# A change to a kernel

A Trainium2 kernel in raw Bass. Each change is traced through the code before it is run; then its result is given, and at the end why.

## The inputs

From the reference program:

~~~python
kernel_name = 'mk_decoder_postln_d2_seqx_r8_f33d34'
~~~

The reference program's inputs, by name, type and shape:

~~~text
x: float32 [128, 64, 128]
ctx_1024: float32 [128, 64, 128]
pos_BxS2: int32 [128, 64]
mask_Bx1xSxS2_ff1: float32 [128, 1, 64, 64]
L0_attn_input_norm_w: float32 [128]
L0_attn_ffn_norm_w: float32 [128]
L0_attn_in_proj_W: float32 [128, 512]
L0_attn_conv_W: float32 [4, 1, 256]
L0_attn_conv_b: float32 [256]
L0_attn_dt_W: float32 [256, 256]
L0_attn_dt_b: float32 [256]
L0_attn_B_W: float32 [256, 64]
L0_attn_C_W: float32 [256, 64]
L0_attn_A_log: float32 [64]
L0_attn_out_proj_W: float32 [256, 128]
L0_attn_gate_W: float32 [128, 256]
L0_attn_up_W: float32 [128, 256]
L0_attn_down_W: float32 [256, 128]
L0_xattn_w_q: float32 [128, 128]
L0_xattn_b_q: float32 [128]
L0_xattn_w_k: float32 [128, 128]
L0_xattn_b_k: float32 [128]
L0_xattn_w_v: float32 [128, 128]
L0_xattn_b_v: float32 [128]
L0_xattn_w_o: float32 [128, 128]
L0_xattn_b_o: float32 [128]
L0_ffn_norm1_w: float32 [128]
L0_ffn_norm2_w: float32 [128]
L0_ffn_wq: float32 [128, 128]
L0_ffn_wk: float32 [128, 128]
L0_ffn_wv: float32 [128, 128]
L0_ffn_wo: float32 [128, 128]
L0_ffn_router_w: float32 [128, 8]
L0_ffn_sh_gate: float32 [128, 256]
L0_ffn_sh_up: float32 [128, 256]
L0_ffn_sh_down: float32 [256, 128]
L0_ffn_e_gate: float32 [8, 128, 256]
L0_ffn_e_up: float32 [8, 128, 256]
L0_ffn_e_down: float32 [8, 256, 128]
L1_attn_Wq: float32 [128, 1024]
L1_attn_Wk: float32 [128, 256]
L1_attn_Wv: float32 [128, 256]
L1_attn_Wo: float32 [1024, 128]
L1_xattn_wq_w: float32 [128, 128]
L1_xattn_wq_b: float32 [128]
L1_xattn_wk_w: float32 [128, 128]
L1_xattn_wk_b: float32 [128]
L1_xattn_wv_w: float32 [128, 128]
L1_xattn_wv_b: float32 [128]
L1_xattn_wo_w: float32 [128, 128]
L1_xattn_wo_b: float32 [128]
L1_ffn_in_proj_w: float32 [4, 384, 128]
L1_ffn_in_proj_b: float32 [4, 384]
L1_ffn_out_proj_w: float32 [4, 128, 128]
L1_ffn_out_proj_b: float32 [4, 128]
L1_ffn_ln1_w: float32 [4, 128]
L1_ffn_ln1_b: float32 [4, 128]
L1_ffn_lin1_w: float32 [4, 512, 128]
L1_ffn_lin1_b: float32 [4, 512]
L1_ffn_lin2_w: float32 [4, 128, 512]
L1_ffn_lin2_b: float32 [4, 128]
L1_ffn_ln2_w: float32 [4, 128]
L1_ffn_ln2_b: float32 [4, 128]
L1_ffn_gate_w: float32 [4, 128]
L1_ffn_gate_b: float32 [4]
~~~

## The kernel

This version passes the check below. Parts that the changes do not touch are left out, as marked.

~~~python
from contextlib import ExitStack
import numpy as np
import concourse.bass as bass
from concourse import mybir
F32 = mybir.dt.float32
BF16 = mybir.dt.bfloat16
I32 = mybir.dt.int32
ACT = mybir.ActivationFunctionType
ALU = mybir.AluOpType
AX = mybir.AxisListType
B, S, D = 128, 64, 128
TILES = B * S // 128
# ... lines 13 to 16 left out
    def __init__(self, sem, per, unit=1):
        self.sem, self.per, self.unit = sem, per, unit
    def at(self, i, k=None):
        v = i * (self.per * self.unit) + ((self.per if k is None else k) * self.unit + 1)
        return max(v, 1) if isinstance(v, int) else v
# ... lines 22 to 26 left out
    def at(self, i, u):
        v = (i - u) * (16 // len(self.sems) * self.per) + (16 * self.per + 1)
        return max(v, 1) if isinstance(v, int) else v
# ... lines 30 to 42 left out
        sem = self.nc.alloc_semaphore(name=f"{self.name}_{name}")
# ... lines 44 to 66 left out
def attention8(nc, sems, ps, name, x_in, x_out, w, ctx=None, pre_norm=False, qkv_bias=False, rope=None,
               causal=False, mask=None, tail="ln", plan=None):
    QUADS = SLOTS // 4 if plan else TILES // 2
# ... lines 70 to 72 left out
    with ExitStack() as mem:
# ... lines 74 to 161 left out
        xT_ready = st.counter("xT_ready", 2 if has_ctx else 1)
# ... lines 163 to 211 left out
        with nc.Block() as block:
# ... lines 213 to 298 left out
            def _(pe):
# ... lines 300 to 319 left out
                def project_qk(i, u):
                    pe.wait_ge(xT_ready.sem, xT_ready.at(i))
# ... lines 322 to 332 left out
                def project_v(i, u):
                    pe.wait_ge(v_ready.sem, v_ready.at(i - 1))
                    ahead = min(i + 3, QUADS - 1) if isinstance(i, int) else i + 3
                    if rope:
                        pe.wait_ge(qs_taken.sem, qs_taken.at(ahead))
                    else:
                        pe.wait_ge(qk_taken.sem, qk_taken.at(ahead))
# ... lines 340 to 430 left out
            def _(act):
# ... lines 432 to 437 left out
                def take_x(i, u):
                    act.wait_ge(xT_done.sem, xT_done.at(i))
                    act.wait_ge(v_done.sem, v_done.at(i - 4))
                    if has_ctx:
                        nc.scalar.copy(xT[:], lead_ps[:, 0:256]).then_inc(xT_ready.sem, 1)
                    kv = lead_ps[:, 256:512] if has_ctx else lead_ps[:, 0:256]
                    nc.scalar.activation(kvT[:, u], kv.rearrange("p (b a k) -> p b a k", b=4, a=1).to_broadcast(
                        [128, 4, 2, 64]), ACT.Identity, scale=norm_w[:, 0:1] if pre_norm else 1.0).then_inc(xT_ready.sem, 1)
                def take_qk(i, u):
# ... lines 447 to 458 left out
                    elif qkv_bias:
# ... lines 460 to 670 left out
                        dve.wait_ge(shifted.sem, shifted.at(i - 1))
                        nc.vector.tensor_reduce(top[:], src, AX.X, ALU.min).then_inc(top_ready.sem, 1)
                        return
                    if not rope:
                        softmax_top(i)
                    dve.wait_ge(top_ready.sem, top_ready.at(i))
                    nc.vector.tensor_tensor(dst, src, top[:].rearrange("p (c a) -> p c a", a=1).to_broadcast([128, 32, 64]),
                                            ALU.subtract).then_inc(shifted.sem, 1)
                def sums(i, u):
                    dve.wait_ge(exp_done.sem, exp_done.at(i))
                    nc.vector.reduce_sum(total[:], p[:, u].rearrange("p (c k) -> p c k", k=64), AX.X).then_inc(
                        summed.sem, 1)
                    dve.wait_ge(p_ready.sem, p_ready.at(i - 1))
                    dve.wait_ge(summed.sem, summed.at(i))
                    nc.vector.reciprocal(rec[:], total[:]).then_inc(rec_ready.sem, 1)
                def finish(i, u):
                    dve.wait_ge(y_done.sem, y_done.at(i))
                    if qkv_bias:
                        dve.wait_ge(biased.sem, biased.at(i))
                    else:
                        dve.wait_ge(xr_loaded.of(u), xr_loaded.at(i, u))
                    if tail != "none":
                        dve.wait_ge(scaled.sem, scaled.at(i - 1))
                    proj = Y_ps.rearrange("p (t d) -> p t d", t=2)
                    if tail == "none":
                        dve.wait_ge(y_stored.of(u), y_stored.at(i - 4, u))
                        nc.vector.tensor_tensor(y[:, u], proj, xr[:, u], ALU.add).then_inc(res_taken.sem, 1)
                        return
                    nc.vector.tensor_tensor(res[:], proj, xr[:, u], ALU.add).then_inc(res_taken.sem, 1)
                    dve.wait_ge(res_taken.sem, res_taken.at(i))
                    for t in range(2):
                        nc.vector.bn_stats(stats[:, t], res[:, t]).then_inc(tailed.sem, 1)
                    dve.wait_ge(tailed.sem, tailed.at(i, 2))
                    nc.vector.tensor_copy(seen[:, 0:1], stats[:, 0, 0:1])
                    for t in range(2):
                        nc.vector.bn_aggr(mv[:, t], stats[:, t]).then_inc(tailed.sem, 1)
                def period(j, u):
                    one, two, three = (u + 1) % 4, (u + 2) % 4, (u + 3) % 4
                    if rope and live(j + 2):
                        add_turned(j + 2, two)
                    if pre_norm and live(j + 5):
                        square_means(j + 5, one)
                    if mask is not None and live(j + 1):
                        mask_scores(j + 1, one)
                    if mask is not None and live(j - 2):
                        finish(j - 2, two)
                    if mask is not None and live(j + 1):
                        mark_dead(j + 1, one)
                    if not rope and mask is None and live(j - 2):
                        finish(j - 2, two)
                    if rope and live(j - 2):
                        finish(j - 2, two)
                    if mask is not None and live(j + 1):
                        softmax_shift(j + 1, one)
                    if live(j):
                        sums(j, u)
                    if rope and live(j + 3):
                        times_cos(j + 3, three)
                    if rope and live(j + 1):
                        softmax_top(j + 1)
                    if rope and live(j + 3):
                        rotate(j + 3, three)
                    if mask is None and live(j + 1):
                        softmax_shift(j + 1, one)
                set_constants()
                dve.wait_ge(w_loaded.sem, w_loaded.at(0))
                dve.wait_ge(consts_set.sem, consts_set.at(0))
                for j in range(FIRST, LO):
                    period(j, j % 4)
                with looped(nc, dve, LO // 4, HI // 4) as r:
                    for u in range(4):
                        period(4 * r + u, u)
                for j in range(HI, LAST + 1):
                    period(j, j % 4)
def mamba(nc, sems, ps, dram, x_in, x_out):
    CHUNKS, T, E, N = TILES // 4, 64, 256, 64
# ... lines 747 to 752 stand in the diff
    NORM_EPS = 1e-5
    x_rows = x_in.rearrange("t p d -> (t p) d")
    out_rows = x_out.rearrange("t p d -> (t p) d")
    with ExitStack() as mem:
        st = Stage(nc, sems, mem, "mb")
        ident = st.sb("ident", [128, 128])
        norm_w = st.sb("norm_w", [128, 1])
        w_in = st.sb("w_in", [128, 4, 128])
        w_conv = st.sb("w_conv", [128, 4, E])
        conv_b = st.sb("conv_b", [128, 2])
        w_dt = st.sb("w_dt", [128, 2, E])
        dt_b = st.sb("dt_b", [128, 2])
        w_bc = st.sb("w_bc", [128, 2, 2 * N])
        w_c2 = st.sb("w_c2", [128, 2, 128])
        w_out = st.sb("w_out", [128, 2, 128])
        a_neg = st.sb("a_neg", [128, 1])
        sel_f = st.sb("sel_f", [128, 2, 128])
        sel = st.sb("sel", [128, 2, 128], BF16)
        own_b = st.sb("own_b", [128, 4, N])
        x = st.sb("x", [128, 4, 128])
        xn = st.sb("xn", [128, 4, 128])
        xT = st.sb("xT", [128, 8, 67])
        xT_tok = st.sb("xT_tok", [128, 4, 128])
        raw = st.sb("raw", [128, 2048])
        xz = st.sb("xz", [128, 2, 2048])
        cn = st.sb("cn", [128, 2, 512])
        ex = st.sb("ex", [128, 1024])
        lp = st.sb("lp", [128, 1024])
        du = st.sb("du", [128, 2, 1024])
        bc_tok = st.sb("bc_tok", [128, 2 * N])
        cb_prod = st.sb("cb_prod", [128, N])
        cb = st.sb("cb", [128, 1])
        cbu = st.sb("cbu", [128, 4, E])
        tm = st.sb("tm", [128, 3 * E])
        rest = st.sb("rest", [128, 3 * E])
        pc = st.sb("pc", [128, 2, 3, 3 * E], BF16)
        ur = st.sb("ur", [128, 2, 16, E], BF16)
        bl = st.sb("bl", [128, 2, 16, 4 * N], BF16)
        cz = st.sb("cz", [128, 2, 4, 16 * 32])
        dA = st.sb("dA", [128, RING, 1024])
        m = st.sb("m", [128, RING, 1024])
        ys = st.sb("ys", [128, E])
        yzT = st.sb("yzT", [128, 2, 128])
        x_res = st.sb("x_res", [128, 2, 128])
        y = st.sb("y", [128, 2, 128])
        msq = st.sb("msq", [128, 4])
        nrstd = st.sb("nrstd", [128, 4])
        half_neg = st.sb("half_neg", [128, 4])
        loads = [(norm_w[:], dram["mb_norm_w"]), (w_in[:], dram["mb_in"]),
                 (w_conv[:].rearrange("p k e -> p (k e)"), bcast_rows(dram["mb_conv_rows"])),
                 (conv_b[:], dram["mb_conv_b"]), (w_dt[:], dram["mb_dt"]), (dt_b[:], dram["mb_dt_b"]),
                 (w_bc[:], dram["mb_bc"]), (w_c2[:], dram["mb_c2"]), (w_out[:], dram["mb_out"]),
                 (a_neg[:], dram["mb_a_log"]), (sel_f[:], dram["mb_sel"]), (own_b[:], dram["mb_own"])]
        w_loaded = st.dma_signal("w_loaded", len(loads))
        ident_loaded = st.dma_signal("ident_loaded")
        x_loaded = st.dma_signal("x_loaded", 4)
        res_loaded = st.slot_signal("res_loaded")
        y_stored = st.slot_signal("y_stored")
        pieces_loaded = st.slot_signal("pieces_loaded", PIECE_DMAS)
        set_pool = st.counter("set_pool", 2)
        zeroed = st.counter("zeroed", 3)
        passed = st.counter("passed")
        sp_passed = st.counter("sp_passed")
        set_act = st.counter("set_act", 3)
        set_dve = st.counter("set_dve", 5)
        normed = st.counter("normed", 4)
        nrstd_ready = st.counter("nrstd_ready", 2)
        scaled = st.counter("scaled")
        xT_done = st.counter("xT_done")
        xT_ready = st.counter("xT_ready", 2)
        conv_done = st.counter("conv_done", 2)
        conv_taken = st.counter("conv_taken", 2)
        gates_done = st.counter("gates_done", 2)
        gates_taken = st.counter("gates_taken", 2)
        tanh_x = st.counter("tanh_x", 2)
        tanh_z = st.counter("tanh_z", 2)
# ... lines 829 to 874 left out
        def before(sig, i, t, parts=1):
# ... lines 876 to 888 left out
        with nc.Block() as block:
# ... lines 890 to 959 left out
            def _(pe):
# ... lines 961 to 1015 left out
                def conv_tap(i, f, n):
                    half, k = n // 4, n % 4
                    if n == 0:
                        pe.wait_ge(xT_ready.sem, xT_ready.at(i))
# ... lines 1020 to 1024 left out
                def gates(i, j):
                    if j == 2:
                        pe.wait_ge(gates_taken.sem, gates_taken.at(i, 1))
                    n = j % 2
                    mm = by_quarters(ps[:, PJ, 256 * n:256 * n + 256], xT_tok[:, j],
                                     w_in[:, 2:4].rearrange("p m e -> p (m e)"), True, True)
                    if n == 1:
                        mm.then_inc(gates_done.sem, 1)
# ... lines 1033 to 1035 left out
                        pe.wait_ge(x_ready.sem, x_ready.at(i, f + 1))
                    if e == 1 and n == 0:
                        pe.wait_ge(dtp_taken.sem, dtp_taken.at(i, 1))
                    mm = by_quarters(ps[:, PJ, 256 * half:256 * half + 256], w_dt[:, f, 128 * e:128 * e + 128],
                                     xz[:, u, 512 * f + 256 * half:512 * f + 256 * half + 256], f == 0, f == 1)
                    if n == 3:
                        mm.then_inc(dtp_done.sem, 1)
                def project_c(i, u, n):
                    half, f = n // 2, n % 2
                    if n == 0:
                        pe.wait_ge(x_ready.sem, x_ready.at(i))
                    mm = by_quarters(ps[:, PJ, 256 * half:256 * half + 256], w_c2[:, f],
                                     xz[:, u, 512 * f + 256 * half:512 * f + 256 * half + 256], f == 0, f == 1)
                    if n == 3:
                        mm.then_inc(c_proj.sem, 1)
                def turn_u(i, j):
                    pe.wait_ge(lp_step.sem, lp_step.at(i))
                    for v in range(2):
                        for f in range(2):
                            mm = nc.tensor.transpose(ps[:, PJ, E * v + 128 * f:E * v + 128 * f + 128],
                                                     du[:, 1 - v, 512 * f + 128 * j:512 * f + 128 * j + 128], ident[:])
                    mm.then_inc(ut_done.sem, 1)
                def project_bc(i, u, j):
                    pe.wait_ge(ut_taken.sem, ut_taken.at(4 * i + j))
                    for f in range(2):
                        mm = by_quarters(ps[:, PJ, 0:2 * N], xc(u, f, j), w_bc[:, f], f == 0, f == 1)
                    mm.then_inc(bc_done.sem, 1)
                def turn_y(i, u, j):
                    pe.wait_ge(yz_ready.sem, yz_ready.at(4 * i + j))
                    for f in range(2):
                        mm = nc.tensor.transpose(ps[:, PJ, 128 * f:128 * f + 128], ys[:, 128 * f:128 * f + 128], ident[:])
                    mm.then_inc(yzT_done.sem, 1)
                def project_out(i, j):
                    pe.wait_ge(yzT_ready.sem, yzT_ready.at(4 * i + j))
                    for f in range(2):
                        mm = by_quarters(ps[:, PJ, 0:128], yzT[:, f], w_out[:, f], f == 0, f == 1)
                    mm.then_inc(out_done.sem, 1)
                def first():
                    pe.wait_ge(ident_loaded.sem, ident_loaded.at(0))
                    for i in range(2):
                        if i == 1:
                            pe.wait_ge(cn_ready.sem, cn_ready.at(0))
                        turn(i)
                        if i == 0:
                            pe.wait_ge(w_loaded.sem, w_loaded.at(0))
                            pe.wait_ge(set_act.sem, set_act.at(0))
                            pe.wait_ge(set_dve.sem, set_dve.at(0))
                        for f in range(2):
                            if f == 1:
                                pe.wait_ge(conv_taken.sem, conv_taken.at(i, 1))
                            for n in range(8):
                                conv_tap(i, f, n)
                        pe.wait_ge(conv_taken.sem, conv_taken.at(i))
                        if i == 0:
                            for e in range(2):
                                for n in range(4):
                                    project_dt(0, 0, e, n)
                            pe.wait_ge(dtp_taken.sem, dtp_taken.at(0))
                        for j in range(4):
                            gates(i, j)
                        pe.wait_ge(gates_taken.sem, gates_taken.at(i))
                        if i == 0:
                            for n in range(4):
                                project_c(0, 0, n)
                    turn_u(0, 0)
                    project_bc(0, 0, 0)
                    pe.wait_ge(bc_taken.sem, bc_taken.at(0))
                    turn_u(0, 1)
                    project_bc(0, 0, 1)
                    products((0, 1), (0, 0), 0)
                    products((0, 2), (0, 1), 0)
                    pe.wait_ge(bc_taken.sem, bc_taken.at(1))
                    for e in range(2):
                        for n in range(4):
                            project_dt(1, 1, e, n)
                def side(i, u, j, tl, lead, trail):
# ... lines 1112 to 1118 stand in the diff
                            pe.wait_ge(cn_ready.sem, cn_ready.at(i + 1))
                        elif j >= 2 and lead >= 2:
                            pe.wait_ge(conv_taken.sem, conv_taken.at(i + 2, j - 1))
                        else:
                            pe.wait_ge(y_ready.sem, y_ready.at(k - 2))
                        if j < 2:
# ... lines 1125 to 1131 stand in the diff
                            project_bc(i + 1, 1 - u, j - 2)
                    if tl == 4 and behind:
                        if ahead:
                            pe.wait_ge(bc_taken.sem, bc_taken.at(k + 2))
                        else:
                            pe.wait_ge(y_ready.sem, y_ready.at(k - 2))
                        if j == 0:
                            turn_y(i - 1, 1 - u, 3)
                        else:
                            turn_y(i, u, j - 1)
                    if tl == 6 and behind:
                        if j == 0:
                            project_out(i - 1, 3)
                        else:
                            project_out(i, j - 1)
                    if tl == 8:
                        if behind:
                            pe.wait_ge(y_ready.sem, y_ready.at(k - 1))
                        else:
                            pe.wait_ge(bc_taken.sem, bc_taken.at(k + 2))
                    if j == 0:
# ... lines 1153 to 1169 stand in the diff
                        if lead >= 2 and tl >= 8:
                            conv_tap(i + 2, 0, tl - 8)
                    elif lead >= 2 and tl >= 8:
                        if j == 2:
                            conv_tap(i + 2, 1, tl - 8)
                        else:
                            project_dt(i + 2, u, (tl - 8) // 4, (tl - 8) % 4)
                def chunk(i, u, lead, trail):
                    for t in range(T):
                        if 1 <= t < T - 1:
                            add_decayed(i, u, t)
                        if t >= 2:
                            contract(i, t - 1)
                        elif t == 0 and trail:
                            contract(i - 1, T - 1)
                        side(i, u, t // 16, t % 16, lead, trail)
                        dt = (i, t + 3) if t + 3 < T else (i + 1, t + 3 - T) if lead and t + 3 > T else None
                        if t < T - 2:
                            products(dt, (i, t + 1) if t else None, u)
                        else:
                            products(dt, (i + 1, t + 2 - T) if lead else None, 1 - u)
                def last():
                    contract(CHUNKS - 1, T - 1)
                    pe.wait_ge(y_ready.sem, y_ready.at(4 * CHUNKS - 2))
                    turn_y(CHUNKS - 1, (CHUNKS - 1) % 2, 3)
                    project_out(CHUNKS - 1, 3)
                loop(pe, chunk, first, last)
            @block.scalar
            def _(act):
                def decay(i, t):
                    act.wait_ge(dt_done.sem, dt_done.at(i, t))
                    act.wait_ge(md_ready.sem, before(md_ready, i, t))
                    nc.scalar.activation(dA[:, t % RING].rearrange("p (g n) -> p g n", g=2), ps[:, DT:DT + 2, :], ACT.Exp, scale=a_neg[:, 0:1]).then_inc(
                        dA_ready.sem, 1)
                def norm(i, j):
                    act.wait_ge(x_loaded.sem, x_loaded.at(i))
                    act.wait_ge(nrstd_ready.sem, nrstd_ready.at(i - 1, 1))
                    act.wait_ge(xT_done.sem, xT_done.at(i - 1))
                    nc.scalar.activation(xn[:, j], x[:, j], ACT.Square, accum_out=msq[:, j:j + 1]).then_inc(
                        normed.sem, 1)
                def take_turn(i):
                    act.wait_ge(xT_done.sem, xT_done.at(i))
                    act.wait_ge(conv_done.sem, conv_done.at(i - 1))
                    act.wait_ge(gates_done.sem, gates_done.at(i - 1))
                    nc.scalar.activation(xT_tok[:].rearrange("p j t -> p (j t)"), ps[:, PJ, :], ACT.Identity,
                                         scale=norm_w[:, 0:1]).then_inc(xT_ready.sem, 1)
                    nc.scalar.activation(xT[:, :, 1:65].rearrange("p b (j l) -> p j b l", j=4),
                                         ps[:, PJ, :].rearrange("p (j b l) -> p j b l", j=4, b=8), ACT.Identity,
                                         scale=norm_w[:, 0:1]).then_inc(xT_ready.sem, 1)
                def take_conv(i, f):
                    act.wait_ge(conv_done.sem, conv_done.at(i, f + 1))
                    act.wait_ge(x_ready.sem, x_ready.at(i - 1, f + 1))
                    nc.scalar.activation(raw[:, 512 * f:512 * f + 512].rearrange("p (j b l) -> p b j l", j=4, b=8),
                                         ps[:, PJ, :].rearrange("p (b j l) -> p b j l", b=8, j=4), ACT.Identity,
                                         bias=conv_b[:, f:f + 1], scale=0.5).then_inc(conv_taken.sem, 1)
                def take_gates(i, half):
                    act.wait_ge(gates_done.sem, gates_done.at(i, half + 1))
                    act.wait_ge(z_ready.sem, z_ready.at(i - 1, half + 1))
                    nc.scalar.activation(raw[:, 1024 + 512 * half:1536 + 512 * half], ps[:, PJ, :], ACT.Identity,
                                         scale=0.5).then_inc(gates_taken.sem, 1)
                def tanh_of_x(i, u, f):
                    act.wait_ge(conv_taken.sem, conv_taken.at(i, f + 1))
                    act.wait_ge(bc_done.sem, bc_done.at(4 * (i - 2) + 3))
                    cols = slice(512 * f, 512 * f + 512)
                    nc.scalar.activation(xz[:, u, cols], raw[:, cols], ACT.Tanh).then_inc(tanh_x.sem, 1)
                def tanh_of_z(i, u, half):
                    act.wait_ge(gates_taken.sem, gates_taken.at(i, half + 1))
                    act.wait_ge(yz_ready.sem, yz_ready.at(4 * (i - 2) + 3))
                    cols = slice(1024 + 512 * half, 1536 + 512 * half)
                    nc.scalar.activation(xz[:, u, cols], raw[:, cols], ACT.Tanh).then_inc(tanh_z.sem, 1)
                def take_c(i, u):
                    act.wait_ge(c_proj.sem, c_proj.at(i))
                    act.wait_ge(cz_ready.sem, cz_ready.at(4 * (i - 2) + 3))
                    nc.scalar.copy(cn[:, u], ps[:, PJ, :]).then_inc(cn_ready.sem, 1)
                def take_dt(i, e):
                    act.wait_ge(dtp_done.sem, dtp_done.at(i, e + 1))
                    act.wait_ge(lp_step.sem, lp_step.at(i - 1))
# ... lines 1247 to 1251 left out
                    act.wait_ge(rest_ready.sem, rest_ready.at(k - 1))
                    act.wait_ge(cbu_ready.sem, cbu_ready.at(k - 1))
                    nc.scalar.copy(tm[:, 0:2 * E], ps[:, PJ, :]).then_inc(ut_taken.sem, 1)
                def take_bc(i, j):
                    k = 4 * i + j
                    act.wait_ge(bc_done.sem, bc_done.at(k))
                    act.wait_ge(own_ready.sem, own_ready.at(k - 1))
                    act.wait_ge(cb_step.sem, cb_step.at(k - 1))
                    nc.scalar.copy(bc_tok[:], ps[:, PJ, 0:2 * N]).then_inc(bc_taken.sem, 1)
                def round_hi(i, j):
                    k = 4 * i + j
                    act.wait_ge(own_ready.sem, own_ready.at(k))
                    act.wait_ge(ut_taken.sem, ut_taken.at(k))
                    act.wait_ge(pieces_loaded.of(j % 2), pieces_loaded.at(k - 2, j % 2))
                    nc.scalar.copy(pc[:, j % 2, 0], tm[:]).then_inc(hi_ready.sem, 1)
                def round_mid(i, j):
                    act.wait_ge(rest_ready.sem, rest_ready.at(4 * i + j))
                    nc.scalar.copy(pc[:, j % 2, 1], rest[:]).then_inc(mid_ready.sem, 1)
                def lay_c(i, u, j):
                    k = 4 * i + j
                    act.wait_ge(cn_ready.sem, cn_ready.at(i))
                    if j >= 2:
                        act.wait_ge(y_summed.sem, y_summed.at(i, 16 * (j - 2) + 15))
                    else:
                        act.wait_ge(y_summed.sem, y_summed.at(i - 1, 16 * (j + 2) + 15))
                    for b2 in range(2):
                        p = slice(64 * b2, 64 * b2 + 64)
                        src = cn[p, u, 128 * j:128 * j + 128].rearrange("p (r b l) -> p r b l", r=4, b=2)[:, :, b2]
                        dst = diagonal_columns(cz[p, j % 2], 16 * b2)
                        nc.scalar.copy(dst, src).then_inc(cz_ready.sem, 1)
                def take_y(i, j):
                    act.wait_ge(y_summed.sem, y_summed.at(i, 16 * j + 15))
                    act.wait_ge(yzT_done.sem, yzT_done.at(4 * i + j - 1))
                    nc.scalar.copy(ys[:], ps[:, YB, 0:E]).then_inc(y_taken.sem, 1)
                def take_turned(i, j):
                    act.wait_ge(yzT_done.sem, yzT_done.at(4 * i + j))
                    act.wait_ge(out_done.sem, out_done.at(4 * i + j - 1))
                    nc.scalar.copy(yzT[:].rearrange("p f t -> p (f t)"), ps[:, PJ, 0:E]).then_inc(yzT_ready.sem, 1)
                def first():
                    for j in range(4):
                        norm(0, j)
                    act.wait_ge(w_loaded.sem, w_loaded.at(0))
                    nc.scalar.copy(sel[:], sel_f[:]).then_inc(set_act.sem, 1)
                    nc.scalar.activation(a_neg[:], a_neg[:], ACT.Exp).then_inc(set_act.sem, 1)
                    nc.scalar.activation(conv_b[:], conv_b[:], ACT.Identity, scale=0.5).then_inc(set_act.sem, 1)
                    act.wait_ge(set_pool.sem, set_pool.at(0))
                    act.wait_ge(set_act.sem, set_act.at(0))
                    for i in range(2):
                        take_turn(i)
                        if i == 0:
                            for j in range(4):
                                norm(1, j)
                        for f in range(2):
                            take_conv(i, f)
                            tanh_of_x(i, i, f)
                        if i == 0:
                            for e in range(2):
                                take_dt(0, e)
                        for half in range(2):
                            take_gates(i, half)
                        if i == 0:
                            take_c(0, 0)
                            for half in range(2):
                                tanh_of_z(0, 0, half)
                    act.wait_ge(zeroed.sem, zeroed.at(0))
                    lay_c(0, 0, 0)
                    for j in range(2):
                        take_u(0, j)
                        take_bc(0, j)
                        round_hi(0, j)
                        round_mid(0, j)
                    decay(0, 1)
                    decay(0, 2)
                    for e in range(2):
                        take_dt(1, e)
                    for j in range(4):
                        norm(2, j)
# ... lines 1329 to 1334 stand in the diff
                            decay(i + 1, t + 3 - T)
                        behind = j > 0 or trail
                        if j == 1 and tl == 0 and lead:
                            take_c(i + 1, 1 - u)
                        if tl == 0 and behind:
                            if j == 0:
                                take_y(i - 1, 3)
                            else:
# ... lines 1343 to 1351 stand in the diff
                            elif tl == 7:
                                round_mid(ip, jp)
                        if tl == 4 and behind:
                            if j == 0:
                                take_turned(i - 1, 3)
                            else:
                                take_turned(i, j - 1)
                        if tl == 9:
                            if j < 3:
                                lay_c(i, u, j + 1)
                            elif lead:
                                lay_c(i + 1, 1 - u, 0)
# ... lines 1364 to 1373 stand in the diff
                            tanh_of_x(i + 2, u, j - 2)
                        if j == 3 and lead >= 2 and tl in (11, 15):
                            take_dt(i + 2, (tl - 11) // 4)
                        if j == 3 and lead >= 3 and tl in (6, 8, 10, 12):
                            norm(i + 3, tl // 2 - 3)
                def last():
                    take_y(CHUNKS - 1, 3)
                    take_turned(CHUNKS - 1, 3)
                loop(act, chunk, first, last)
            @block.gpsimd
            def _(pool):
                def norm_scale(i):
                    pool.wait_ge(normed.sem, normed.at(i))
                    pool.sem_inc(passed.sem, 1)
                    nc.gpsimd.tensor_scalar(nrstd[:], msq[:], 1.0 / D, NORM_EPS, ALU.mult, ALU.add).then_inc(
                        nrstd_ready.sem, 1)
                    pool.wait_ge(nrstd_ready.sem, nrstd_ready.at(i, 1))
                    nc.gpsimd.tensor_tensor(nrstd[:], nrstd[:], half_neg[:], ALU.pow).then_inc(nrstd_ready.sem, 1)
                def scale(i):
                    pool.wait_ge(nrstd_ready.sem, nrstd_ready.at(i))
                    pool.wait_ge(xT_done.sem, xT_done.at(i - 1))
                    pool.sem_inc(passed.sem, 1)
                    for j in range(4):
                        ins = nc.gpsimd.tensor_scalar(xn[:, j], x[:, j], nrstd[:, j:j + 1], None, ALU.mult)
                    ins.then_inc(scaled.sem, 1)
                def gate_x(i, u, f):
                    pool.wait_ge(tanh_x.sem, tanh_x.at(i, f + 1))
                    cols = slice(512 * f, 512 * f + 512)
                    nc.gpsimd.tensor_tensor(xz[:, u, cols], xz[:, u, cols], raw[:, cols], ALU.mult).then_inc(x_scaled.sem, 1)
                    pool.wait_ge(x_scaled.sem, x_scaled.at(i, f + 1))
                    nc.gpsimd.tensor_tensor(xz[:, u, cols], xz[:, u, cols], raw[:, cols], ALU.add).then_inc(x_ready.sem, 1)
                def gate_z(i, u, half):
                    pool.wait_ge(tanh_z.sem, tanh_z.at(i, half + 1))
                    cols = slice(1024 + 512 * half, 1536 + 512 * half)
                    nc.gpsimd.tensor_tensor(xz[:, u, cols], xz[:, u, cols], raw[:, cols], ALU.mult).then_inc(z_scaled.sem, 1)
                    pool.wait_ge(z_scaled.sem, z_scaled.at(i, half + 1))
                    nc.gpsimd.tensor_tensor(xz[:, u, cols], xz[:, u, cols], raw[:, cols], ALU.add).then_inc(z_ready.sem, 1)
                def step_size(i, u, first, last):
                    for h, n in STEPS[first:last]:
                        cols = slice(512 * h, 512 * h + 512)
                        e, p, d = ex[:, cols], lp[:, cols], du[:, 0, cols]
                        if n == 1:
                            pool.wait_ge(dtp_taken.sem, dtp_taken.at(i, h + 1))
                        else:
                            pool.wait_ge(lp_step.sem, lp_step.at(i, STEPS.index((h, n - 1)) + 1))
                        if n == 10:
                            pool.wait_ge(ut_done.sem, ut_done.at(4 * (i - 1) + 3))
                        if n in (3, 5, 7, 9):
                            ins = nc.gpsimd.tensor_tensor(p, p, e, ALU.mult)
                        elif n == 11:
                            pool.wait_ge(x_ready.sem, x_ready.at(i, h + 1))
                            ins = nc.gpsimd.tensor_tensor(du[:, 1, cols], d, xz[:, u, cols], ALU.mult)
                        else:
                            pool.sem_inc(passed.sem, 1)
                            if n == 1:
                                ins = nc.gpsimd.tensor_scalar(e, e, 0.11, None, ALU.min)
                            elif n == 2:
                                ins = nc.gpsimd.tensor_scalar(p, e, LOG1P[4], LOG1P[3], ALU.mult, ALU.add)
                            elif n == 10:
                                ins = nc.gpsimd.tensor_scalar(d, p, 1e-3, 0.1, ALU.max, ALU.min)
                            else:
                                ins = nc.gpsimd.tensor_scalar(p, p, 1.0, LOG1P[4 - n // 2], ALU.mult, ALU.add)
                        ins.then_inc(lp_step.sem, 1)
                def own_rows(i, j):
                    k = 4 * i + j
                    pool.wait_ge(bc_taken.sem, bc_taken.at(k))
                    pool.wait_ge(hi_ready.sem, hi_ready.at(k - 1))
                    nc.gpsimd.tensor_tensor(tm[:, 2 * E:3 * E].rearrange("p (c n) -> p c n", c=4), own_b[:],
                                            bc_tok[:, 0:N].rearrange("p (a n) -> p a n", a=1).to_broadcast([128, 4, N]),
                                            ALU.mult).then_inc(own_ready.sem, 1)
                    pool.wait_ge(cb_ready.sem, cb_ready.at(k - 1))
                    nc.gpsimd.tensor_tensor(cb_prod[:], bc_tok[:, 0:N], bc_tok[:, N:2 * N], ALU.mult).then_inc(
                        cb_step.sem, 1)
                def direct(i, j):
                    k = 4 * i + j
                    pool.wait_ge(ut_taken.sem, ut_taken.at(k))
# ... lines 1450 to 1487 left out
                def chunk(i, u, lead, trail):
                    for t in range(T):
# ... lines 1490 to 1497 left out
                        if j < 2 or lead:
# ... lines 1499 to 1501 left out
                            elif tl == 6:
                                split_rest(ip, jp)
                            elif tl == 8:
                                split_lo(ip, jp)
                            elif tl == 12:
                                direct(ip, jp)
                        if j == 0 and lead:
                            if tl in (4, 7):
                                gate_z(i + 1, 1 - u, tl // 3 - 1)
                            elif tl == 0:
                                step_size(i + 1, 1 - u, 4, 6)
                            elif tl in (5, 9, 10, 11, 13, 14, 15):
# ... lines 1514 to 1529 left out
            def _(dve):
# ... lines 1531 to 1537 left out
                def first_steps():
                    for n in range(1, 12):
                        for h in range(2):
# ... lines 1541 to 1549 left out
                            elif n in (3, 5, 7, 9):
                                ins = nc.vector.tensor_tensor(p, p, e, ALU.mult)
                            elif n in (4, 6, 8):
                                ins = nc.vector.tensor_scalar(p, p, LOG1P[4 - n // 2], None, ALU.add)
                            elif n == 10:
                                ins = nc.vector.tensor_scalar(d, p, 1e-3, 0.1, ALU.max, ALU.min)
                            elif n == 11:
# ... lines 1557 to 1627 left out
                def chunk(i, u, lead, trail):
                    for t in range(1, T):
# ... lines 1630 to 1639 left out
                        if tl == 11:
                            if j < 2:
                                weigh_bc(i, j + 2)
                            elif lead:
# ... lines 1644 to 1959 left out
def moe_sort(nc, sems, ps, dram, kept, x_in, xn_out):
# ... lines 1961 to 1963 left out
    hT, gates, rows, tokens, expert = kept
    with ExitStack() as mem:
# ... lines 1966 to 1970 left out
        before = st.sb("before", [128, 128])
# ... lines 1972 to 2022 left out
        with nc.Block() as block:
# ... lines 2024 to 2115 left out
            def _(dve):
# ... lines 2117 to 2174 left out
                step(nc.vector.reciprocal(gates[:, 0], m1[:]))
                step(nc.vector.tensor_tensor(gates[:, 1], m2[:], gates[:, 0], ALU.mult))
# ... lines 2177 to 2215 left out
def moe_experts(nc, sems, ps, dram, kept, xn_in, y_out):
# ... lines 2217 to 2219 left out
    with ExitStack() as mem:
# ... lines 2221 to 2237 left out
        xT_ready = st.counter("xT_ready")
# ... lines 2239 to 2244 left out
        with nc.Block() as block:
# ... lines 2246 to 2275 left out
            def _(pe):
                def turn(i):
                    pe.wait_ge(fetched[i % DEEP], 64 * (i // DEEP + 1))
                    pe.wait_ge(xT_ready.sem, xT_ready.at(i - 1))
# ... lines 2280 to 2282 left out
                def gate_up(i, f):
                    pe.wait_ge(xT_ready.sem, xT_ready.at(i))
# ... lines 2285 to 2312 left out
            def _(act):
                for dst, src in loads:
                    act.dma_start(dst, src).then_inc(w_loaded.sem, 16)
                def take(i):
                    act.wait_ge(xT_done.sem, xT_done.at(i))
                    act.wait_ge(gu_done.sem, gu_done.at(i - 2))
                    nc.scalar.activation(tT[:, i % 2], ps[:, 6, :], ACT.Identity, scale=norm_w[:, 0:1]).then_inc(
                        xT_ready.sem, 1)
# ... lines 2321 to 2350 left out
def moe_join(nc, sems, ps, dram, kept, x_skip, x_in, y_in, x_out):
    CHUNKS, DEEP = TILES // 4, 3
    hT, gates, rows, _, _ = kept
    y_rows = y_in.rearrange("t p d -> (t p) d")
    with ExitStack() as mem:
# ... lines 2356 to 2389 left out
        with nc.Block() as block:
# ... lines 2391 to 2465 left out
            def _(dve):
# ... lines 2467 to 2480 left out
                def add_parts(i):
                    dve.wait_ge(fetched[i % DEEP], 128 * (i // DEEP + 1))
                    dve.wait_ge(summed.sem, summed.at(i))
                    for r in range(2):
                        for t in range(4):
                            n = 4 * i + t
                            ins = nc.vector.scalar_tensor_tensor(acc[:, i % 2, t], part[:, i % DEEP, r, t],
                                                                 gates[:, r, n:n + 1], acc[:, i % 2, t], ALU.mult, ALU.add)
# ... lines 2489 to 2516 left out
def sparse_moe(nc, sems, ps, dram, x_skip, x_in, x_out):
    normed = nc.dram_tensor("moe_normed", (TILES, 128, D), F32, kind="Internal").ap()
    made = nc.dram_tensor("moe_made", (MOE_TILES, 128, D), F32, kind="Internal").ap()
    with ExitStack() as mem:
        kept = (mem.enter_context(nc.sbuf_tensor("moe_hT", [128, TILES // 4, 512], F32)),
# ... lines 2522 to 2528 left out
def gqa(nc, sems, ps, dram, x_in, x_out):
    QUADS = TILES // 2
    SCALE = 64.0 ** -0.5
    FIRST, LO, HI, LAST = -3, 4, QUADS - 4, QUADS + 1
    with ExitStack() as mem:
# ... lines 2534 to 2623 left out
        with nc.Block() as block:
# ... lines 2625 to 2655 left out
            def _(pe):
# ... lines 2657 to 2679 left out
                def turn_q(i, t, vp):
# ... lines 2681 to 2685 left out
                    elif vp == 0:
# ... lines 2687 to 2981 left out
def route(nc, sems, ps, dram, x_in, plan):
    E = 4
    QUADS = SLOTS // 4
# ... lines 2985 to 2989 left out
        before = st.sb("before", [128, 128])
# ... lines 2991 to 3003 left out
        both = st.sb("both", [128, E])
# ... lines 3005 to 3125 left out
def expert_ffn(nc, sems, ps, dram, t_in, t_out, plan):
# ... lines 3127 to 3129 left out
    with ExitStack() as mem:
# ... lines 3131 to 3182 left out
        with nc.Block() as block:
# ... lines 3184 to 3248 left out
            def _(act):
                def take_turn(i, u):
                    act.wait_ge(turn_done.sem, turn_done.at(i))
                    act.wait_ge(up_done.sem, up_done.at(i - 2))
                    nc.scalar.activation(tT[:, u % 2], ps[:, 6, :], ACT.Identity, scale=w[:, u, 1029:1030],
                                         bias=w[:, u, 1030:1031]).then_inc(turn_taken.sem, 1)
# ... lines 3255 to 3265 left out
                def chunk(i, u):
                    if not is_last(i):
                        take_turn(i + 1, (u + 1) % DEEP)
# ... lines 3269 to 3271 left out
                take_turn(0, 0)
# ... lines 3273 to 3543 left out
def build(nc, dram, out):
    with ExitStack() as sems:
        ps = sems.enter_context(nc.psum_tensor("ps", [128, 8, 512], F32))
# ... lines 3547 to 3563 left out
        def mixture(src, dst):
            plan = {"batch": nc.dram_tensor("plan_batch", (1, SLOTS), I32, kind="Internal").ap(),
                    "expert": nc.dram_tensor("plan_expert", (1, SLOTS // 4), I32, kind="Internal").ap(),
# ... lines 3567 to 3596 left out
~~~

## The check

Each version is built for the chip and then run in the instruction-level simulator with its race detector on. The run must end, and the outputs must be finite and agree with the reference within bounds. A version can fail by a data race, a semaphore race, a deadlock, NaN or inf, wrong values, a read of memory that it has not written, or a refusal by the build. The simulator fills memory that was never written with NaN and refuses most reads of bytes that still belong to an earlier tile. The race detector takes semaphore waits and drains, with what follows from them, as order. Queue order serves between TensorE's matmuls and transposes, except in the row-tile case below; on another engine it does not order a compute instruction's write after an earlier compute instruction's read, whatever the distance. It also counts as data races, when nothing orders them, two engines on one PSUM bank and 32-partition quadrant, reads included; two matmuls from different row tiles of one tiling mode into one bank and quadrant; and two Pool instructions in which different Q7 cores both read or both write the same 16 partitions, the cores being counted from each operand's start partition. A wait on an engine's compute instruction covers its earlier compute instructions. Most reads of SBUF or PSUM bytes last written under another tensor's name are refused, padding included.

## Change 1, to the kernel above

~~~diff
--- before.py
+++ after.py
@@ -747,6 +747,7 @@
     RING = 4
     UB, DT, YB, PJ = 0, 4, 6, 7
     PIECE_DMAS = 21
+    UT = [1, 2, 1, 1]
     LOG1P = [1.0, -0.49999812, 0.33319481, -0.24638286, 0.16045432]
     STEPS = [(0, 1), (0, 2), (0, 3), (0, 4), (1, 1), (1, 2), (0, 5), (0, 6), (0, 7), (0, 8), (0, 9), (1, 3), (1, 4), (1, 5),
              (1, 6), (1, 7), (1, 8), (1, 9), (0, 10), (0, 11), (1, 10), (1, 11)]
@@ -1112,7 +1113,7 @@
                     k = 4 * i + j
                     ahead = j < 2 or lead
                     behind = j > 0 or trail
-                    if tl == 1 and ahead:
+                    if tl == UT[j] and ahead:
                         if j == 0 and lead:
                             pe.wait_ge(dtp_taken.sem, dtp_taken.at(i + 1))
                         elif j == 1 and lead:
@@ -1125,7 +1126,7 @@
                             turn_u(i, j + 2)
                         else:
                             turn_u(i + 1, j - 2)
-                    if tl == 2 and ahead:
+                    if tl == UT[j] + 1 and ahead:
                         if j < 2:
                             project_bc(i, u, j + 2)
                         else:
@@ -1153,17 +1154,14 @@
                         if lead >= 2:
                             if tl == 8:
                                 turn(i + 2)
-                            elif tl == 10:
+                            elif tl == 9:
                                 pe.wait_ge(xT_ready.sem, xT_ready.at(i + 2))
-                            if tl in (10, 11, 12, 13):
-                                gates(i + 2, tl - 10)
-                        if lead and tl == 14:
-                            if lead >= 2:
+                            if tl in (9, 10, 11, 12):
+                                gates(i + 2, tl - 9)
+                        if lead and tl >= 13:
+                            if lead >= 2 and tl == 13:
                                 pe.wait_ge(gates_taken.sem, gates_taken.at(i + 2))
-                            project_c(i + 1, 1 - u, 0)
-                            project_c(i + 1, 1 - u, 1)
-                        if lead and tl == 15:
-                            project_c(i + 1, 1 - u, 2)
+                            project_c(i + 1, 1 - u, tl - 13)
                     elif j == 1:
                         if lead and tl == 0:
                             project_c(i + 1, 1 - u, 3)
@@ -1329,6 +1327,8 @@
                 def chunk(i, u, lead, trail):
                     for t in range(T):
                         j, tl = t // 16, t % 16
+                        if j == 0 and lead >= 2 and tl == 8:
+                            take_turn(i + 2)
                         if t + 3 < T:
                             decay(i, t + 3)
                         elif lead and t + 3 > T:
@@ -1343,9 +1343,9 @@
                                 take_y(i, j - 1)
                         if j < 2 or lead:
                             ip, jp = (i, j + 2) if j < 2 else (i + 1, j - 2)
-                            if tl == 1:
+                            if tl == UT[j]:
                                 take_u(ip, jp)
-                            elif tl == 2:
+                            elif tl == UT[j] + 1:
                                 take_bc(ip, jp)
                             elif tl == 5:
                                 round_hi(ip, jp)
@@ -1364,10 +1364,8 @@
                         if j == 0 and lead and tl in (3, 6):
                             tanh_of_z(i + 1, 1 - u, tl // 3 - 1)
                         if j == 0 and lead >= 2:
-                            if tl == 8:
-                                take_turn(i + 2)
-                            elif tl in (11, 13):
-                                take_gates(i + 2, (tl - 11) // 2)
+                            if tl in (10, 12):
+                                take_gates(i + 2, (tl - 10) // 2)
                         if j in (1, 2) and lead >= 2 and tl == 15:
                             take_conv(i + 2, j - 1)
                         if j in (2, 3) and lead >= 2 and tl == 3:
~~~

### Trace

1. The hunks in order.
 - Constants: adds `UT = [1, 2, 1, 1]`.
 - PE `side`: `turn_u` moves to tl = UT[j] and `project_bc` to UT[j]+1. Only j = 1 changes, from tl 1/2 to 2/3 (bank PJ = 7, `ut_done`, `bc_done`).
 - PE j = 0: the `xT_ready` wait and `gates` move from tl 10..13 to 9..12. `project_c` n = 0,1,2 moves from tl 14,14,15 to 13,14,15. The `gates_taken` wait moves from 14 to 13.
 - ACT: `take_turn(i + 2)` stays at tl 8 but now precedes `decay(i, 11)`.
 - ACT: `take_u`/`take_bc` follow UT.
 - ACT: `take_gates` moves from tl 11,13 to 10,12. No buffer or semaphore is added.

2. Bank 7 in j = 0, middle trip, i = 5, k = 20, lead >= 2. tl 1 is `turn_u(5,2)` after `dtp_taken.at(6)`. tl 2 is `project_bc(5,0..)` for j+2, after `ut_taken`. tl 4 waits `bc_taken.at(22)`, then `turn_y(4,..,3)`. tl 6 is `project_out(4,3)` after `yzT_ready`. tl 8 waits `y_ready.at(19)`, the reader of that output, then `turn(7)`. tl 9 waits `xT_ready.at(7)`; that counter has two increments per trip, so both PSUM reads in `take_turn(7)` are complete before `gates(7,0)` writes. This place closes on the full count.

3. Can gates 2 and 3 overwrite unread halves? `gates(7,0)` at tl 9 writes columns 0:256 and `gates(7,1)` at tl 10 writes 256:512 and increments `gates_done`. At tl 11 `gates(7,2)` first waits `gates_taken.at(i, 1)`, the first take. At tl 12 `gates(7,3)` increments again. tl 13 waits full `gates_taken.at(7)` before `project_c`. Every write follows the read of its predecessor.

4. `project_c` count: tl-13 gives 0, 1, 2, and j = 1 tl 0 keeps n = 3. Order is (half 0,f 0), (0,1), (1,0), (1,1). The group at columns 0:256 is finished before n = 2 starts the group at 256:512. The Trainium skill's PSUM page says a starting matmul clears the bits of the whole bank on its quadrants; the first group is already complete, so nothing is lost. `add_decayed`, `contract` and `products` interleave, but the named bases put them in other banks (UB 0, DT 4, YB 6), and no other PJ user is at tl 13..16. `c_proj` still increments once. n = 0 waits `x_ready.at(i + 1)`; `project_dt(i + 1)` in the previous chunk's j = 3 needed the same x, so one tl earlier creates no cycle.

5. With lead = 1 (i = CHUNKS-2) there is no turn or gates. PJ last held `project_out`, and tl 8 waits `y_ready.at(k - 1)` there. `project_c` at tl 13 is then free to write. For i = 0 with trail false, tl 8 waits `bc_taken.at(k + 2)` instead; also covered. With lead = 0 no `project_c` is issued, and the j = 1 `turn_u` takes the `y_ready.at(k - 2)` branch, while tl 8 of j = 0 had already waited `y_ready.at(k - 1)`.

6. Does `take_turn` before `decay(i, 11)` make a cycle? ACT at t = 8 waits `xT_done.at(i + 2)`, from `turn` in PE's `side` at t = 8. PE issues `products((i, 11), ...)` only after that `side`. So `decay(i, 11)`, which waits `dt_done.at(i, 11)`, could never run before `turn`. What precedes `turn` on PE (`products` t = 7, `add_decayed` t = 8, `contract` 7) needs decays up to 9, and ACT has issued up to 10 by t = 7. Its other waits, `conv_done.at(i + 1)` and `gates_done.at(i + 1)`, belong to the previous chunk. No cycle forms.

7. Order lost by that swap: PE's `xT_ready` wait at t = 9 formerly came after `decay(i, 11)` on ACT, and now covers only `decay(i, 10)`. Does `products` at t = 9, writing DT for step 12, lean on it against `decay(i, 11)` reading banks 4 and 5? The `products` body is left out. However, the same DT handoff occurs each t, and at j = 0 tl 7 or j = 2 tl 9, say, no `side` wait in the printed lines concerns an ACT take after the needed decay. The recurring handoff therefore cannot rest on `xT_ready`. The `gates_taken` waits are in the same position. The printed lines show no dependence.

8. `take_gates` one step earlier. ACT t = 10 first does `decay(i, 13)`, whose `dt_done` comes from PE t = 10 after `gates(1)`. PE t = 11 waits for the take, already next on ACT's queue. ACT t = 12 does `decay(i, 15)`, fed by PE t = 12 after `gates(3)`; PE t = 13 waits for the second take. It overwrites raw 1024:2048, last read by `tanh_of_z(i + 1)` and `gate_z(i + 1)`. The take waits `z_ready.at(i + 1, half + 1)`. Pool runs these at tl 4 and 7, fed by ACT at tl 3 and 6, all before tl 10. `z_ready` follows both raw readers through `tanh_z` and `z_scaled`, so both order and progress hold.

9. `xT_tok` and `xT`: `gates(i+2,·)` at tl 9 reads after both `take_turn` writes. The next `take_turn` waits `gates_done` and `conv_done`. `lay_c` at ACT tl 9 sits between; for j = 0 it waits `y_summed.at(i - 1, 63)`, from `contract(i - 1, 63)` at PE t = 0, independent of the gates.

10. j = 1: PE t = 16 issues n = 3, ACT t = 16 runs `decay(i,19)` and `take_c(i+1)`. PE t = 18 waits `cn_ready.at(i + 1)`, then `turn_u(i,3)`. ACT t = 18 has `take_u`; PE t = 19 `project_bc` waits `ut_taken`; ACT t = 19 `take_bc`; PE t = 20 waits `bc_taken.at(k + 2)` before `turn_y`. ACT at t = 20 does `take_turned`. PE and ACT keep the same order of PJ tenants. `round_hi` stays at tl 5, behind both takes. Could Pool's `own_rows`, whose tl is left out, block a predecessor of `take_bc`? `take_u` needs `rest_ready` and `cbu_ready` of the previous k, issued in the previous quarter (split 6, direct 12). Those are already past on Pool.

11. `UT` is a list local to `mamba`, closed over by both functions; j runs 0..3, within its length. Static indices only, no shape or memory growth.

12. The balance: no wait is dropped, and each moved producer and consumer keeps its relative order. The riskiest access is DT rewritten at t = 9 after the swap of `take_turn` with `decay(i, 11)`; it rests on the per-step handoff that other steps need without `xT_ready`. For bank 7 the closing line is `pe.wait_ge(gates_taken.sem, gates_taken.at(i + 2))` at tl 13. The forecast is a pass, with the left-out bodies as the remaining doubt.

Verdict before the run: it passes the check (chance of passing: 88 in 100).

### Result

The version passed the check.

## Why change 1 passed

A near version failed with a data race:

~~~text
PsumBankConflict: PSUM bank conflict (core 0): PE WRITE(ps) and the earlier Activation READ(ps) both use PSUM bank 7, partitions 0-31, and nothing orders them: the earlier instruction is Activation instruction #67 and engine PE is only synchronized with Activation instructions through #66.
Prior Instruction I-15263 : ACT Activation out=[dt.float32@mb_xT_set+1:[[536, 128], [16, 4], [67, 8], [1, 16]]] in=[dt.float32@ps_set+3584:[[4096, 128], [1, 512]], 0, dt.float32@mb_norm_w_set:[[1, 128], [1, 1]], 0] func=ActivationFunctionType.Identity  update:S[mb_xT_ready]++1
[cut]
~~~

From that version to this one:

~~~diff
--- before.py
+++ after.py
@@ -1156,5 +1156,5 @@
                                 turn(i + 2)
                             elif tl == 9:
-                                pe.wait_ge(xT_ready.sem, xT_ready.at(i + 2, 1))
+                                pe.wait_ge(xT_ready.sem, xT_ready.at(i + 2))
                             if tl in (9, 10, 11, 12):
                                 gates(i + 2, tl - 9)
@@ -1328,4 +1328,6 @@
                     for t in range(T):
                         j, tl = t // 16, t % 16
+                        if j == 0 and lead >= 2 and tl == 8:
+                            take_turn(i + 2)
                         if t + 3 < T:
                             decay(i, t + 3)
@@ -1363,7 +1365,5 @@
                             tanh_of_z(i + 1, 1 - u, tl // 3 - 1)
                         if j == 0 and lead >= 2:
-                            if tl == 8:
-                                take_turn(i + 2)
-                            elif tl in (10, 12):
+                            if tl in (10, 12):
                                 take_gates(i + 2, (tl - 10) // 2)
                         if j in (1, 2) and lead >= 2 and tl == 15:
~~~

The easiest place to break is PSUM bank 7 where `gates(i + 2, 0)` now starts at tl 9, one step after `take_turn(i + 2)` at tl 8. `take_turn` reads `ps[:, PJ, :]` twice, first into `xT_tok`, then into `xT`, and each activation adds one to `xT_ready`. Between the transposes and the gates, the line that keeps the bank right is `pe.wait_ge(xT_ready.sem, xT_ready.at(i + 2))`. With two increments per trip, the value for trip 7 is 17; `at(7, 1)` is 16 and covers only the first read.

The near version waited for `xT_ready.at(i + 2, 1)`. Its message names an Activation read at `ps_set+3584` (7 × 512) that writes `mb_xT_set`, Activation #67, with PE synchronized only through #66. That is the second copy. The PE instruction is cut off; it is likely the first gates matmul. Of the two copies, that matmul reads only `xT_tok`, so its data was ready, but its output bank was still being read.

The deciding rule is in the check's text and the message, and the Trainium skill's PSUM page says the same: a TensorE write and a ScalarE read of one bank and quadrant must be ordered. The near version also placed `take_turn` after `decay(i, 11)`; moving it ahead adds no order needed for bank 7.

On a chip. No chip run of this version is shown, and a pass in the simulator leaves that open.

The trace in hindsight. The forecast was right. Step 2 decided it: it counted two increments per trip and required both PSUM reads before `gates(7,0)` writes.

Step 12 is false where it says "For bank 7 the closing line is `pe.wait_ge(gates_taken.sem, gates_taken.at(i + 2))` at tl 13". That wait orders `project_c` after the gate copies; the first gates write at tl 9 is closed by the full `xT_ready` wait, as step 2 had it. Step 2 also slips in `project_bc(5,0..)`: the second argument is `u`, which is 1 for i = 5; nothing in its argument depends on that.

Steps 4, 7 and 10 rested partly on left-out bodies. The pass settles, for the simulator, step 7's doubt about `products` and `decay(i, 11)`, and step 10's about Pool and a deadlock.

To carry over. When a TensorE write into a shared PSUM bank is moved closer to its reader, count every instruction that reads the bank and check that the wait covers the last one, even if the new matmul needs only the first one's output.
